# A change to a kernel

A Trainium2 kernel in raw Bass. Each change is traced through the code before it is run; then its result is given, and at the end why.

## The inputs

From the reference program:

~~~python
kernel_name = 'mk_flamingo_gated_d1_seqx_r4_2a80f2'
~~~

The reference program's inputs, by name, type and shape:

~~~text
x: float32 [4, 512, 512]
itok_BxS_13_99985: int32 [4, 512]
ctx_2048: float32 [4, 512, 512]
g_xattn: float32 [1]
g_ffn: float32 [1]
L0_ffn_gate_w: float32 [2048, 512]
L0_ffn_gate_b: float32 [2048]
L0_ffn_val_w: float32 [2048, 512]
L0_ffn_val_b: float32 [2048]
L0_ffn_out_w: float32 [512, 2048]
L0_ffn_out_b: float32 [512]
~~~

## The kernel

This version passes the check below. Parts that the changes do not touch are left out, as marked.

~~~python
import concourse.bass as bass
from concourse import mybir
from contextlib import ExitStack
def gated_block(nc, x, token_ids, ctx_w, g_xattn, g_ffn, gate_w, gate_b, val_w, val_b, out_w, out_b, out):
    f32, f16, bf16 = mybir.dt.float32, mybir.dt.float16, mybir.dt.bfloat16
    i32, u32 = mybir.dt.int32, mybir.dt.uint32
    ALU, ACT, AX = mybir.AluOpType, mybir.ActivationFunctionType, mybir.AxisListType
    P = 128
    B, S, D = x.shape
    N = B * S
    E = ctx_w.shape[0]
    H = gate_w.shape[0]
    KD = D // P
    TILES = N // P
    UNITS = TILES + E - 1
    COLS = N // P
    PER_EXPERT = 25000 // E
    HC = H // D
    G = H // P
    EPS = 1e-5
# ... lines 21 to 30 stand in the diff
    tok_v = token_ids.rearrange("b (q c) -> (b q) c", c=COLS)
    x1_rows = nc.dram_tensor("x1_rows", (N, ROW), f32, kind="Internal").ap()
    ctx = ExitStack()
    with ctx:
        def sb(name, shape, dt):
            return ctx.enter_context(nc.sbuf_tensor(name, shape, dt))
        def sem(name):
            return ctx.enter_context(nc.semaphore(name))
        raw = sb("raw", [P, 3 * G, D], f32)
        raw_flat = raw[:, :, :].rearrange("p g d -> p (g d)")
        tern = sb("tern", [P, 3 * G, D], bf16)
        w_hi = sb("w_hi", [P, E * KD, D], f16)
        w_lo = sb("w_lo", [P, E * KD, D], f16)
        xg = sb("xg", [P, XG, D], f32)
        h_sb = sb("h_sb", [P, D], f32)
        silu_sb = sb("silu_sb", [P, D], f32)
        gu_sb = sb("gu_sb", [P, D], f32)
        turned = sb("turned", [P, 4, D], f16)
        hT_hi, hT_lo, guT_hi, guT_lo = (turned[:, i, :] for i in range(4))
        x1_sb = sb("x1_sb", [P, 2, ROW], f32)
        sign_sb = sb("sign_sb", [P, 2, 2 * D], bf16)
        ident32 = sb("ident32", [P, P], f32)
        ident16 = sb("ident16", [P, P], bf16)
        ones32 = sb("ones32", [P, P], f32)
        ones16 = sb("ones16", [P, P], bf16)
# ... lines 56 to 62 stand in the diff
        mean_var = sb("mean_var", [P, 2], f32)
        rstd = sb("rstd", [P, 1], f32)
        bn6 = sb("bn6", [P, 2, 6], f32)
        halves = sb("halves", [P, 2], f32)
        magic = sb("magic", [P, 2], f32)
# ... lines 68 to 74 stand in the diff
        gam_sum = sb("gam_sum", [P, 3], f32)
        var_eps = sb("var_eps", [P, 2], f32)
        one = sb("one", [P, 1], f32)
# ... lines 78 to 106 stand in the diff
            at[0] += n
            return v if dt == f32 else v.bitcast(dt)
        bias_g, bias_v, bias_o = area(H), area(H), area(D)
        g_pre = area(2 * D).rearrange("p (b d) -> p b d", b=2)
        s_post = area(2 * D).rearrange("p (b d) -> p b d", b=2)
        v_pre = area(2 * D).rearrange("p (b d) -> p b d", b=2)
        x1_in = area(XG * ROW).rearrange("p (b d) -> p b d", b=XG)
        z = area(2 * H).rearrange("p (b d) -> p b d", b=2)
        xn = area(D)
        assert at[0] <= G * D * 2
# ... lines 117 to 122 left out
        y_out = area(2 * D).rearrange("p (b d) -> p b d", b=2)
        sc = area(16 * TILES).rearrange("p (t k) -> p t k", k=16)
        assert at[0] <= 3 * G * D
        bank = [ctx.enter_context(nc.psum_tensor(f"bank{i}", [P, D], f32)) for i in range(8)]
        hT_ps, a_ps, guT_ps, y_ps = bank[0:4]
# ... lines 128 to 135 stand in the diff
        o_ps = bank[7]
        tok_loaded, gates_loaded = sem("tok_loaded"), sem("gates_loaded")
        ctx_loaded = [sem(f"ctx_loaded{e}") for e in range(E)]
# ... lines 139 to 145 stand in the diff
        scattered = [sem(f"scattered{n}") for n in range(2)]
        rstd_made = sem("rstd_made")
        unit_bn, unit_aggr, x1_bn, x1_stats, eps_added, x1_ready = (
            sem("unit_bn"), sem("unit_aggr"), sem("x1_bn"), sem("x1_stats"), sem("eps_added"), sem("x1_ready"))
        h_made, hT_done, hThi_made, hTlo_made = sem("h_made"), sem("hT_done"), sem("hThi_made"), sem("hTlo_made")
        a_done, silu_made, gu_made = sem("a_done"), sem("silu_made"), sem("gu_made")
        guT_done, guThi_made, guTlo_made = sem("guT_done"), sem("guThi_made"), sem("guTlo_made")
        y_done, x1_made = sem("y_done"), sem("x1_made")
        abs_summed, gam_done, gam_step, gam_made = sem("abs_summed"), sem("gam_done"), sem("gam_step"), sem("gam_made")
        rounded, signed, wT_done, wT_kept = sem("rounded"), sem("signed"), sem("wT_done"), sem("wT_kept")
        bias_loaded = sem("bias_loaded")
        x1_loaded = [sem(f"x1_loaded{n}") for n in range(XG)]
        xn_made, x_step, xs_made, xq_made, xi_made, xiT_done, xiT_kept = (
            sem("xn_made"), sem("x_step"), sem("xs_made"), sem("xq_made"), sem("xi_made"), sem("xiT_done"), sem("xiT_kept"))
        g_done, v_done, g_made, v_made, s_made, z_made = (
            sem("g_done"), sem("v_done"), sem("g_made"), sem("v_made"), sem("s_made"), sem("z_made"))
        zmax_made, z_step, zs_made, zq_made, zi_made, ziT_done, ziT_kept = (
            sem("zmax_made"), sem("z_step"), sem("zs_made"), *([sem(f"{name}{half}") for half in range(2)] for name in (
                "zq_made", "zi_made", "ziT_done", "ziT_kept")))
        xs2_made, zs2_made, outgam_made = sem("xs2_made"), sem("zs2_made"), sem("outgam_made")
        o_done, o_made, biased, stored = sem("o_done"), sem("o_made"), sem("biased"), [sem("stored0"), sem("stored1")]
        block = ctx.enter_context(nc.Block())
        def flat(ap):
            return ap.rearrange("p a b -> p (a b)")
        @block.sync
        def _(sp):
            sp.dma_start(tok[:, :], tok_v).then_inc(tok_loaded, 16)
# ... lines 173 to 186 stand in the diff
            sp.dma_start(bias_o, out_b.partition_broadcast(P)).then_inc(bias_loaded, 16)
            for n in range(2):
                sp.wait_ge(scattered[n], 16 * ((UNITS + 1 - n) // 2))
            for t in range(XG):
                sp.dma_start(x1_in[:, t, :], x1_rows[t * P:(t + 1) * P, :]).then_inc(x1_loaded[t], 16)
            with sp.Fori(0, TILES // XG - 1) as r:
                for n in range(XG):
                    t = r * XG + n
                    sp.wait_ge(o_made, t + 1)
                    sp.dma_start(out_rows[bass.ds(t * P, P), :], y_out[:, n % 2, :]).then_inc(stored[n % 2], 16)
                    sp.dma_start(x1_in[:, n, :], x1_rows[bass.ds(t * P + XG * P, P), :]).then_inc(x1_loaded[n], 16)
            for t in range(TILES - XG, TILES):
                sp.wait_ge(o_made, t + 1)
                sp.dma_start(out_rows[t * P:(t + 1) * P, :], y_out[:, t % 2, :]).then_inc(stored[t % 2], 16)
            for n in range(2):
# ... lines 202 to 209 stand in the diff
            pool.wait_ge(consts_made, 1)
            nc.gpsimd.affine_select(out=before16[:, :], in_=before16[:, :], compare_op=ALU.is_gt, fill=0.0,
                                    base=0, pattern=[[1, P]], channel_multiplier=-1).then_inc(consts16, 1)
            nc.gpsimd.memset(ident32[:, :], 0.0).then_inc(consts_made, 1)
# ... lines 214 to 228 stand in the diff
                nc.gpsimd.indirect_dma_start(
# ... lines 230 to 235 stand in the diff
                    in_=x1_sb[:, j % 2, :], in_offset=None, bounds_check=N - 1, oob_is_err=False,
                ).then_inc(scattered[j % 2], 16)
            eps_adds = [0]
            def rstd_of(var, to, kind, stats, n, made):
                pool.wait_ge(stats, n + 1)
# ... lines 241 to 243 left out
                nc.gpsimd.tensor_tensor(eps, var, halves[:, 1:2], ALU.add).then_inc(eps_added, 1)
                eps_adds[0] += 1
                pool.wait_ge(eps_added, eps_adds[0])
                nc.gpsimd.tensor_tensor(to, eps, halves[:, 0:1], ALU.pow).then_inc(made, 1)
# ... lines 248 to 252 left out
            def round_pair(p):
                m = p // (G // 2)
                if p % (G // 2) == 0:
                    pool.wait_ge(gam_made, m + 1)
                    for q in range(4):
# ... lines 258 to 266 stand in the diff
            for j in range(UNITS + 2):
                if j + 2 < UNITS:
                    unit_rstd(j + 2)
# ... lines 270 to 276 stand in the diff
                    round_pair(2 * (j + 1 - W_SLOT) + 1)
            def zi_free(u):
# ... lines 279 to 285 stand in the diff
                                        ALU.add, ALU.mult).then_inc(zi_made[half], 1)
            def z_chunk(t, c):
                pool.wait_ge(s_made, HC * t + c + 1)
                pool.wait_ge(v_made, HC * t + c + 1)
                nc.gpsimd.tensor_tensor(flat(z[:, bass.ds(t % 2, 1), c * D:(c + 1) * D]), s_post[:, c % 2, :],
                                        v_pre[:, c % 2, :], ALU.mult).then_inc(z_made, 1)
            def add_bias(t):
                pool.wait_ge(xn_made, t + 1)
                v = flat(x1_in[:, bass.ds(t % XG, 1), 0:D])
                nc.gpsimd.tensor_tensor(v, v, bias_o, ALU.add).then_inc(biased, 1)
            pool.wait_ge(z_step, 1)
            def slot(t, before=True, before2=True, after=True, unit=True):
                if unit:
                    z_chunk(t, 0)
                if after:
                    add_bias(t + 1)
                if unit:
                    z_chunk(t, 1)
                if before2:
                    zi_free(t - 1)
                if unit:
                    z_chunk(t, 2)
                if before:
                    unshift_z(t, 0)
                if unit:
                    z_chunk(t, 3)
                if before:
                    unshift_z(t, 1)
# ... lines 314 to 318 left out
            slot(TILES - 1, after=False)
            slot(TILES, after=False, unit=False)
        @block.tensor
        def _(pe):
            pe.wait_ge(consts16, 3)
            pe.wait_ge(mask_made, 1)
            mask_flat = flat(mask[:, :, :])
            nc.tensor.matmul(prefix_ps, before16[:, :], mask_flat, start=True, stop=False)
            for s in range(1, COLS + 1):
                last = nc.tensor.matmul(prefix_ps[:, s * E:], ones16[:, :], mask_flat[:, 0:(COLS + 1 - s) * E],
                                        start=False, stop=(s == COLS))
            last.then_inc(prefix_done, 1)
            def ctx_group(n):
                e, kd = n // KD, n % KD
                if n == 0:
# ... lines 334 to 363 stand in the diff
            def turn_gu(j):
                pe.wait_ge(gu_made, j + 1)
                for k in range(KD):
                    last = nc.tensor.transpose(guT_ps[:, k * P:(k + 1) * P], gu_sb[:, k * P:(k + 1) * P], ident32[:, :])
                last.then_inc(guT_done, 1)
            def turn_pair(p, b, first=False):
                pe.wait_ge(signed, p + 1)
                if not first:
                    pe.wait_ge(wT_kept, p - 1)
                for i in range(2):
                    for k in range(KD):
# ... lines 375 to 386 stand in the diff
                    for b in range(2):
                        turn_pair(2 * (j - W_SLOT - 1) + b, b, first_pairs)
                if before:
                    pe.wait_ge(guTlo_made, j)
# ... lines 391 to 411 stand in the diff
            for b in range(2):
                turn_pair(PAIRS - 2 + b, b)
            def turn_x(t):
                pe.wait_ge(xi_made, t + 1)
                for k in range(KD):
                    last = nc.tensor.transpose(xiT_ps[:, k * P:(k + 1) * P], xi[:, k * P:(k + 1) * P], ident16[:, :])
                last.then_inc(xiT_done, 1)
            def gate_val(t, c, start=False):
                n = HC * t + c
                for m, (ps, made, done) in enumerate(((g_ps, g_made, g_done), (v_ps, v_made, v_done))):
                    if not (start and c < 2):
                        pe.wait_ge(made, n - 1)
                    for k in range(KD):
                        rhs = tern[:, m * G + c * KD:m * G + (c + 1) * KD, k * P:(k + 1) * P]
                        last = nc.tensor.matmul(ps[c % 2][:, :].rearrange("p (a b) -> p a b", b=P),
                                                flat(xiT[:, bass.ds(t % 2, 1), k * P:(k + 1) * P]), rhs, start=(k == 0), stop=(k == KD - 1))
                    last.then_inc(done, 1)
            def turn_z(t, half):
                pe.wait_ge(zi_made[half], t + 1)
                for k in range(G // 2):
                    c = half * H // 2 + k * P
                    last = nc.tensor.transpose(ziT_ps[half][:, k * P:(k + 1) * P], zi[:, c:c + P], ident16[:, :])
                last.then_inc(ziT_done[half], 1)
            def down(t, half, start=False):
# ... lines 436 to 438 left out
                for k in range(half * G // 2, (half + 1) * G // 2):
                    last = nc.tensor.matmul(o_ps[:, :], ziT[:, k, :], tern[:, 2 * G + k, :],
                                            start=(k == 0), stop=(k == G - 1))
                if half == 1:
                    last.then_inc(o_done, 1)
            def ffn_slot(t, unit=True, before=True, after=True, start=False, start_down=False):
# ... lines 445 to 456 left out
                if before:
                    down(t - 2, 1)
                if after:
                    turn_x(t + 1)
                if unit:
                    gate_val(t, 3)
            pe.wait_ge(wT_kept, PAIRS)
            turn_x(0)
            ffn_slot(0, before=False, start=True)
            ffn_slot(1, before=False)
            ffn_slot(2, start_down=True)
            with pe.Fori(3, TILES - 1) as t:
                ffn_slot(t)
            ffn_slot(TILES - 1, after=False)
            for t in (TILES, TILES + 1):
# ... lines 472 to 484 stand in the diff
            def silu(j):
                act.wait_ge(a_done, j + 1)
                nc.scalar.activation(silu_sb[:, :], a_ps[:, :], ACT.Silu, scale=1 / (H_SCALE * W_SCALE)).then_inc(silu_made, 1)
# ... lines 488 to 511 stand in the diff
                if unit:
                    silu(j)
                if after:
                    h_hi(j + 1)
# ... lines 516 to 528 stand in the diff
            def x_round(t):
                act.wait_ge(xs_made, t + 1)
                nc.scalar.activation(xq, xn, ACT.Identity, scale=flat(sc[:, bass.ds(t, 1), 2:3]),
                                     bias=magic[:, 0:1]).then_inc(xq_made, 1)
            def x_unshift(t, start=False):
# ... lines 534 to 536 left out
                nc.scalar.activation(xi, xq, ACT.Identity, bias=magic[:, 1:2]).then_inc(xi_made, 1)
            def x_keep(t):
                act.wait_ge(xiT_done, t + 1)
                nc.scalar.activation(flat(xiT[:, bass.ds(t % 2, 1), :]), xiT_ps, ACT.Copy).then_inc(xiT_kept, 1)
            def z_round(t, half, start=False):
# ... lines 542 to 545 left out
                nc.scalar.activation(zq[:, a:b], flat(z[:, bass.ds(t % 2, 1), a:b]), ACT.Identity,
                                     scale=flat(sc[:, bass.ds(t, 1), 12:13]), bias=magic[:, 0:1]).then_inc(zq_made[half], 1)
            def silu_gate(t, c, start=False):
# ... lines 549 to 552 left out
                nc.scalar.activation(s_post[:, c % 2, :], g_pre[:, c % 2, :], ACT.Silu).then_inc(s_made, 1)
            def z_keep(t, half):
                act.wait_ge(ziT_done[half], t + 1)
                nc.scalar.activation(flat(ziT[:, half * G // 2:(half + 1) * G // 2, :]), ziT_ps[half], ACT.Copy).then_inc(ziT_kept[half], 1)
# ... lines 557 to 583 left out
            with act.Fori(2, TILES - 1) as t:
                ffn_slot(t)
            ffn_slot(TILES - 1, after=False)
            ffn_slot(TILES, unit=False, after=False)
            ffn_slot(TILES + 1, unit=False, before=False, after=False)
        @block.vector
        def _(dve):
            steps = [0]
            def then(ins):
                steps[0] += 1
                ins.then_inc(route_step, 1)
                dve.wait_ge(route_step, steps[0])
            v = nc.vector
# ... lines 597 to 647 stand in the diff
            def norm(j):
                dve.wait_ge(rstd_made, j + 1)
                v.tensor_scalar(h_sb[:, :], unit_rows(j), mean_var[:, 0:1], rstd[:, 0:1],
                                ALU.subtract, ALU.mult).then_inc(h_made, 1)
            def unit_stats(j):
                dve.wait_ge(gathered[j % XG], j // XG * 16 + 16)
# ... lines 654 to 658 left out
            def h_low(j):
                dve.wait_ge(hThi_made, j + 1)
                v.scalar_tensor_tensor(hT_lo, hT_ps[:, :], H_SCALE, hT_hi, ALU.mult, ALU.subtract).then_inc(hTlo_made, 1)
            def gu(j):
                dve.wait_ge(silu_made, j + 1)
                v.scalar_tensor_tensor(gu_sb[:, :], a_ps[:, :], 1 / (H_SCALE * W_SCALE), silu_sb[:, :],
                                       ALU.mult, ALU.mult).then_inc(gu_made, 1)
            def gu_low(j):
                dve.wait_ge(guThi_made, j + 1)
                v.scalar_tensor_tensor(guT_lo, guT_ps[:, :], GU_SCALE, guT_hi, ALU.mult, ALU.subtract).then_inc(guTlo_made, 1)
            def x1(j):
# ... lines 670 to 672 left out
                v.scalar_tensor_tensor(x1_sb[:, j % 2, 0:D], y_ps[:, :], y_scale[:, 0:1], xg[:, j % XG, :],
                                       ALU.mult, ALU.add).then_inc(x1_made, 1)
                dve.wait_ge(x1_made, j + 1)
                v.bn_stats(bn6[:, 1, :], x1_sb[:, j % 2, 0:D]).then_inc(x1_bn, 1)
            def x1_aggr(j):
                dve.wait_ge(x1_bn, j + 1)
                v.bn_aggr(x1_sb[:, j % 2, MEAN:ROW], bn6[:, 1, :]).then_inc(x1_stats, 1)
            def keep_pair(p, b):
                dve.wait_ge(wT_done, p + 1)
# ... lines 682 to 706 stand in the diff
                if j >= 2:
                    x1_aggr(j - 2)
                if j < UNITS:
                    gu(j)
                if j + 1 < UNITS:
                    h_low(j + 1)
                if j + 2 < UNITS:
                    unit_stats(j + 2)
                if 0 <= j - W_SLOT - 1 < PAIRS // 2:
                    for b in range(2):
                        keep_pair(2 * (j - W_SLOT - 1) + b, b)
                if j + 2 < UNITS:
# ... lines 719 to 726 stand in the diff
            def col(t, k, w=1):
                return flat(sc[:, bass.ds(t, 1), k:k + w])
            def tile_rows(t):
                return flat(x1_in[:, bass.ds(t % XG, 1), 0:D])
            def tile_norm(t, start=False):
                if not start:
                    dve.wait_ge(xq_made, t)
                of = bass.ds(t % XG, 1)
                v.tensor_scalar(xn, tile_rows(t), flat(x1_in[:, of, MEAN:MEAN + 1]), flat(x1_in[:, of, RSTD:RSTD + 1]),
                                ALU.subtract, ALU.mult).then_inc(xn_made, 1)
            def x_max(t):
                dve.wait_ge(xn_made, t + 1)
                v.tensor_reduce(col(t, 0), xn, AX.X, ALU.max, apply_absolute_value=True).then_inc(x_step, 1)
            def x_gamma(t):
                dve.wait_ge(x_step, 2 * t + 1)
                v.tensor_scalar(col(t, 1), col(t, 0), 1e-5, 1 / QMAX, ALU.max, ALU.mult).then_inc(x_step, 1)
            def x_scales(t):
                dve.wait_ge(x_step, 2 * t + 2)
                v.reciprocal(col(t, 2), col(t, 1)).then_inc(xs_made, 1)
                v.tensor_scalar(col(t, 3, 2), gam[:, 0:2], col(t, 1), None, ALU.mult).then_inc(xs2_made, 1)
            def pre_gate(t, c, start=False):
# ... lines 748 to 753 left out
                v.scalar_tensor_tensor(g_pre[:, c % 2, :], g_ps[c % 2][:, :], col(t, 3), bias_g[:, c * D:(c + 1) * D],
                                       ALU.mult, ALU.add).then_inc(g_made, 1)
            def pre_val(t, c, start=False):
# ... lines 757 to 760 left out
                v.scalar_tensor_tensor(v_pre[:, c % 2, :], v_ps[c % 2][:, :], col(t, 4), bias_v[:, c * D:(c + 1) * D],
                                       ALU.mult, ALU.add).then_inc(v_made, 1)
# ... lines 763 to 766 left out
            def z_max_all(t):
                dve.wait_ge(zmax_made, HC * t + HC)
                v.tensor_reduce(col(t, 9), col(t, 5, 4), AX.X, ALU.max).then_inc(z_step, 1)
            def z_gamma(t):
                dve.wait_ge(z_step, 2 * t + 2)
                v.tensor_scalar(col(t, 11), col(t, 9), 1e-5, 1 / QMAX, ALU.max, ALU.mult).then_inc(z_step, 1)
# ... lines 773 to 856 left out
~~~

## The check

Each version is built for the chip and then run in the instruction-level simulator with its race detector on. The run must end, and the outputs must be finite and agree with the reference within bounds. A version can fail by a data race, a semaphore race, a deadlock, NaN or inf, wrong values, a read of memory that it has not written, or a refusal by the build. The simulator fills memory that was never written with NaN and refuses most reads of bytes that still belong to an earlier tile.

## Change 1, to the kernel above

~~~diff
--- before.py
+++ after.py
@@ -21,10 +21,12 @@
     MAGIC = 12582912.0
     H_SCALE, W_SCALE, GU_SCALE = 64.0, 256.0, 4.0
     QMAX = 127.0
+    CEIL = MAGIC * P
     OFF = 2 * N
     XG = 4
     MEAN, RSTD, ROW = D, D + 1, D + 2
     W_SLOT = 8
+    GAMMA_SLOT = (4, 8, 12)
     PAIRS = 3 * G // 2
     x_rows = x.rearrange("b s d -> (b s) d")
     out_rows = out.rearrange("b s d -> (b s) d")
@@ -56,7 +58,6 @@
         before16 = sb("before16", [P, P], bf16)
         mask = sb("mask", [P, COLS + 1, E], bf16)
         tok = sb("tok", [P, COLS], i32)
-        perm_sb = sb("perm_sb", [P, 3 * UNITS], f32)
         gather_at = sb("gather_at", [P, UNITS], u32)
         scatter_at = sb("scatter_at", [P, UNITS], u32)
         expert_row = sb("expert_row", [1, UNITS], i32)
@@ -68,7 +69,7 @@
         gates = sb("gates", [P, 2], f32)
         tanh_g = sb("tanh_g", [P, 2], f32)
         y_scale = sb("y_scale", [P, 1], f32)
-        abs_sum = sb("abs_sum", [P, 12], f32)
+        abs_sum = sb("abs_sum", [P, PAIRS], f32)
         gam = sb("gam", [P, 3], f32)
         inv_gam = sb("inv_gam", [P, 3], f32)
         out_gam = sb("out_gam", [P, 1], f32)
@@ -78,29 +79,23 @@
         route = h_sb[:, :]
         ge = route[:, 0:3 * COLS].rearrange("p (k c) -> p k c", k=3)
         tokf = route[:, 48:64]
-        tiles_of = route[:, 64:68]
-        tiles_raw = route[:, 68:72]
-        tile_base = route[:, 72:76]
-        base = route[:, 76:80]
+        ceiled = route[:, 64:68]
+        raised = route[:, 68:72]
+        base = route[:, 72:76]
         place = route[:, 80:144].rearrange("p (c e) -> p c e", e=E)
         place_m = route[:, 144:208].rearrange("p (c e) -> p c e", e=E)
         slot_f = route[:, 208:224]
         unit_a = route[:, 224:240]
         unit_f = route[:, 240:256]
         row_f = route[:, 256:272]
-        inv = route[:, 272:272 + UNITS]
-        inv2 = route[:, 300:300 + UNITS]
-        scat_f = route[:, 330:330 + UNITS]
-        perm_f = route[:, 360:360 + UNITS]
+        absent = route[:, 272:272 + UNITS]
         exp_f = route[:, 390:390 + 3 * UNITS].rearrange("p (k u) -> p k u", k=3)
         iotas = gu_sb[:, :]
-        iota_col = iotas[:, 0:P]
-        iota_row = iotas[:, P:P + 1]
-        iota_off = iotas[:, P + 1:P + 2]
-        iota_c = iotas[:, 160:160 + COLS]
-        row_hot = turned[:, :, :].rearrange("p a b -> p (a b)").bitcast(bf16).rearrange("p (c r) -> p c r", r=P)
-        unit_hot = silu_sb[:, :].bitcast(bf16)[:, 0:COLS * 3 * UNITS].rearrange(
-            "p (c k u) -> p c k u", c=COLS, k=3)
+        iota_unit = iotas[:, 0:UNITS]
+        iota_id = iotas[:, 32:32 + COLS]
+        iota_col = iotas[:, 64:128].bitcast(f16)
+        row_hot = turned[:, :, :].rearrange("p a b -> p (a b)").rearrange("p (c r) -> p c r", r=P)
+        unit_hot = silu_sb[:, 0:COLS * UNITS].bitcast(f16).rearrange("p (k c u) -> p k c u", k=2, c=COLS)
         at = [0]
         def area(n, dt=f32):
             v = raw_flat[:, at[0]:at[0] + n]
@@ -128,8 +123,9 @@
         wT_ps = [bank[4][:, :].bitcast(bf16), bank[5][:, :].bitcast(bf16)]
         small = bank[6]
         prefix_ps = small[:, 0:(COLS + 1) * E]
-        perm_ps = small[:, 128:128 + 3 * UNITS]
+        perm_ps = small[:, 128:128 + UNITS]
         gam_ps = bank[7]
+        ctx_bank = [bank[n] for n in (2, 3, 4, 5, 1, 7)]
         g_ps, v_ps = bank[0:2], bank[2:4]
         ziT_ps = wT_ps
         xiT_ps = bank[6][:, :].bitcast(bf16)[:, 0:D]
@@ -139,7 +135,9 @@
         raw_loaded = [sem(f"raw_loaded{n}") for n in range(12)]
         consts_made, consts32, consts16 = sem("consts_made"), sem("consts32"), sem("consts16")
         mask_made, prefix_done, hot_made, perm_done = sem("mask_made"), sem("prefix_done"), sem("hot_made"), sem("perm_done")
-        route_step, indices_made = sem("route_step"), sem("indices_made")
+        route_step, gather_ready, scatter_ready, experts_ready = (
+            sem("route_step"), sem("gather_ready"), sem("scatter_ready"), sem("experts_ready"))
+        unit_hot_made, silu_first = sem("unit_hot_made"), sem("silu_first")
         ctxT_done, whi_made, wlo_made = sem("ctxT_done"), sem("whi_made"), sem("wlo_made")
         tanh_made, yscale_made = sem("tanh_made"), sem("yscale_made")
         gathered = [sem(f"gathered{n}") for n in range(XG)]
@@ -173,14 +171,23 @@
             for e in range(E):
                 sp.dma_start(raw[:, 2 * G + KD * e:2 * G + KD * (e + 1), :],
                              ctx_w[e, :, :].rearrange("(c p) d -> p c d", p=P)).then_inc(ctx_loaded[e], 16)
-            for n, w in enumerate((gate_w, val_w)):
-                for q in range(4):
+            sp.dma_start(gates[:, 0:1], g_xattn.partition_broadcast(P)).then_inc(gates_loaded, 16)
+            sp.dma_start(gates[:, 1:2], g_ffn.partition_broadcast(P)).then_inc(gates_loaded, 16)
+            for q in range(XG):
+                sp.wait_ge(gathered[q], 16)
+            for n in range(12):
+                if n >= XG:
+                    sp.wait_ge(gathered[n % XG], 16 * (n // XG + 1))
+                m, q = n // 4, n % 4
+                if m < 2:
+                    w = (gate_w, val_w)[m]
                     rows = w[q * 4 * P:(q + 1) * 4 * P, :].rearrange("(g p) d -> p g d", p=P)
-                    sp.dma_start(raw[:, n * G + 4 * q:n * G + 4 * q + 4, :], rows).then_inc(raw_loaded[4 * n + q], 16)
-            sp.wait_ge(ctxT_done, E * KD)
-            for q in range(4):
-                cols = out_w[q * P:(q + 1) * P, :].rearrange("p (g m) -> p g m", m=P)
-                sp.dma_start(raw[:, 2 * G:3 * G, q * P:(q + 1) * P], cols).then_inc(raw_loaded[8 + q], 16)
+                    sp.dma_start(raw[:, m * G + 4 * q:m * G + 4 * q + 4, :], rows).then_inc(raw_loaded[n], 16)
+                else:
+                    if q == 0:
+                        sp.wait_ge(ctxT_done, E * KD)
+                    cols = out_w[q * P:(q + 1) * P, :].rearrange("p (g m) -> p g m", m=P)
+                    sp.dma_start(raw[:, 2 * G:3 * G, q * P:(q + 1) * P], cols).then_inc(raw_loaded[n], 16)
             sp.wait_ge(signed, G)
             sp.dma_start(bias_g, gate_b.partition_broadcast(P)).then_inc(bias_loaded, 16)
             sp.dma_start(bias_v, val_b.partition_broadcast(P)).then_inc(bias_loaded, 16)
@@ -202,8 +209,7 @@
                 sp.wait_ge(stored[n], 16 * TILES // 2)
         @block.gpsimd
         def _(pool):
-            nc.gpsimd.dma_start(gates[:, 0:1], g_xattn.partition_broadcast(P)).then_inc(gates_loaded, 16)
-            nc.gpsimd.dma_start(gates[:, 1:2], g_ffn.partition_broadcast(P)).then_inc(gates_loaded, 16)
+            nc.gpsimd.memset(one[:, :], 1.0).then_inc(consts32, 1)
             nc.gpsimd.memset(mask[:, COLS, :], 0.0).then_inc(consts16, 1)
             nc.gpsimd.memset(ones16[:, :], 1.0).then_inc(consts16, 1)
             nc.gpsimd.memset(before16[:, :], 1.0).then_inc(consts_made, 1)
@@ -214,15 +220,15 @@
             pool.wait_ge(consts_made, 2)
             nc.gpsimd.affine_select(out=ident32[:, :], in_=ident32[:, :], compare_op=ALU.not_equal, fill=1.0,
                                     base=0, pattern=[[-1, P]], channel_multiplier=1).then_inc(consts_made, 1)
+            for ap, pattern, first, step in ((iota_unit, [[P, UNITS]], 0, 0), (iota_id, [[1, COLS]], 1, COLS),
+                                             (iota_col, [[1, P]], 0, 0)):
+                nc.gpsimd.iota(ap, pattern=pattern, base=first, channel_multiplier=step,
+                               allow_small_or_imprecise_dtypes=True).then_inc(consts32, 1)
+            for ap, value in ((halves[:, 0:1], -0.5), (halves[:, 1:2], EPS),
+                              (magic[:, 0:1], MAGIC), (magic[:, 1:2], -MAGIC), (ones32[:, :], 1.0)):
+                nc.gpsimd.memset(ap, value).then_inc(consts32, 1)
             pool.wait_ge(consts_made, 3)
             nc.gpsimd.tensor_copy(ident16[:, :], ident32[:, :]).then_inc(consts16, 1)
-            for ap, pattern, first, step in ((iota_col, [[1, P]], 0, 0), (iota_row, [[0, 1]], 0, 1),
-                                             (iota_off, [[0, 1]], OFF, 1), (iota_c, [[1, COLS]], 0, 0)):
-                nc.gpsimd.iota(ap, pattern=pattern, base=first, channel_multiplier=step,
-                               allow_small_or_imprecise_dtypes=True).then_inc(consts32, 1)
-            for ap, value in ((ones32[:, :], 1.0), (halves[:, 0:1], -0.5), (halves[:, 1:2], EPS),
-                              (magic[:, 0:1], MAGIC), (magic[:, 1:2], -MAGIC), (one[:, :], 1.0)):
-                nc.gpsimd.memset(ap, value).then_inc(consts32, 1)
             def gather(j):
                 if j >= XG:
                     pool.wait_ge(x1_made, j - XG + 1)
@@ -230,6 +236,8 @@
                     out=xg[:, j % XG, :], out_offset=None, in_=x_rows,
                     in_offset=bass.IndirectOffsetOnAxis(ap=gather_at[:, j:j + 1], axis=0)).then_inc(gathered[j % XG], 16)
             def scatter(j):
+                if j == 0:
+                    pool.wait_ge(scatter_ready, 1)
                 pool.wait_ge(x1_ready, j + 1)
                 nc.gpsimd.indirect_dma_start(
                     out=x1_rows, out_offset=bass.IndirectOffsetOnAxis(ap=scatter_at[:, j:j + 1], axis=0),
@@ -258,9 +266,9 @@
                         pool.wait_ge(raw_loaded[4 * m + q], 16)
                 w = flat(raw[:, 2 * p:2 * p + 2, :])
                 nc.gpsimd.tensor_scalar(w, w, inv_gam[:, m:m + 1], magic[:, 0:1], ALU.mult, ALU.add).then_inc(rounded, 1)
-            pool.wait_ge(consts32, 10)
-            pool.wait_ge(indices_made, 3)
-            for j in range(3):
+            pool.wait_ge(consts32, 9)
+            pool.wait_ge(gather_ready, 1)
+            for j in range(XG):
                 gather(j)
             for j in range(2):
                 unit_rstd(j)
@@ -270,7 +278,7 @@
                 if j >= 2:
                     x1_rstd(j - 2)
                     scatter(j - 2)
-                if j + 3 < UNITS:
+                if XG <= j + 3 < UNITS:
                     gather(j + 3)
                 if W_SLOT <= j + 1 < W_SLOT + PAIRS // 2:
                     round_pair(2 * (j + 1 - W_SLOT))
@@ -279,7 +287,7 @@
                 for half in range(2):
                     pool.wait_ge(ziT_done[half], u)
             def unshift_z(u, half):
-                pool.wait_ge(consts32, 10)
+                pool.wait_ge(consts32, 9)
                 pool.wait_ge(zq_made[half], u)
                 a, b = half * H // 2, (half + 1) * H // 2
                 nc.gpsimd.tensor_scalar(zi[:, a:b], zq[:, a:b], magic[:, 1:2], one[:, 0:1],
@@ -334,30 +342,33 @@
                     pe.wait_ge(consts_made, 3)
                 if kd == 0:
                     pe.wait_ge(ctx_loaded[e], 16)
-                if n >= 4:
-                    pe.wait_ge(wlo_made, n - 3)
+                if n >= len(ctx_bank):
+                    pe.wait_ge(wlo_made, n - len(ctx_bank) + 1)
                 for c in range(KD):
-                    last = nc.tensor.transpose(bank[n % 4][:, c * P:(c + 1) * P],
+                    last = nc.tensor.transpose(ctx_bank[n % len(ctx_bank)][:, c * P:(c + 1) * P],
                                                raw[:, 2 * G + KD * e + c, kd * P:(kd + 1) * P], ident32[:, :])
                 last.then_inc(ctxT_done, 1)
             for n in range(4):
                 ctx_group(n)
-            pe.wait_ge(hot_made, 2)
+            pe.wait_ge(unit_hot_made, 1)
             for c in range(COLS):
-                last = nc.tensor.matmul(perm_ps, row_hot[:, c, :], unit_hot[:, c, :, :].rearrange("p k u -> p (k u)"),
+                pe.wait_ge(hot_made, c + 1)
+                last = nc.tensor.matmul(perm_ps, row_hot[:, c, :], unit_hot[:, 1, c, :],
                                         start=(c == 0), stop=(c == COLS - 1))
             last.then_inc(perm_done, 1)
-            for n in range(4, E * KD):
+            for n in range(4, E * KD - 2):
                 ctx_group(n)
             def turn_h(j):
                 pe.wait_ge(h_made, j + 1)
                 for k in range(KD):
                     last = nc.tensor.transpose(hT_ps[:, k * P:(k + 1) * P], h_sb[:, k * P:(k + 1) * P], ident32[:, :])
                 last.then_inc(hT_done, 1)
-            def product(acc, hi, lo, j):
+            def product(acc, hi, lo, j, wlo=None):
                 e4 = pe.value_load(expert_row[0:1, bass.ds(j, 1)], min_val=0, max_val=(E - 1) * KD)
-                for k in range(KD):
-                    for i, (a, w) in enumerate(((hi, w_hi), (hi, w_lo), (lo, w_hi))):
+                for i, (a, w) in enumerate(((hi, w_hi), (lo, w_hi), (hi, w_lo))):
+                    if i == 2 and wlo is not None:
+                        pe.wait_ge(wlo_made, wlo)
+                    for k in range(KD):
                         last = nc.tensor.matmul(acc[:, :], a[:, k * P:(k + 1) * P], flat(w[:, bass.ds(e4 + k, 1), :]),
                                                 start=(k == 0 and i == 0), stop=(k == KD - 1 and i == 2))
                 return last
@@ -375,12 +386,12 @@
                         c = i * D + k * P
                         last = nc.tensor.transpose(wT_ps[b][:, c:c + P], sign_sb[:, b, c:c + P], ident16[:, :])
                 last.then_inc(wT_done, 1)
-            def slot(j, before=True, unit=True, after=True, pairs=False, first_pairs=False):
+            def slot(j, before=True, unit=True, after=True, pairs=False, first_pairs=False, wlo=None):
                 if before:
                     turn_gu(j - 1)
                 if unit:
                     pe.wait_ge(hTlo_made, j + 1)
-                    product(a_ps, hT_hi, hT_lo, j).then_inc(a_done, 1)
+                    product(a_ps, hT_hi, hT_lo, j, wlo).then_inc(a_done, 1)
                 if after:
                     turn_h(j + 1)
                 if pairs:
@@ -391,21 +402,29 @@
                     if not (isinstance(j, int) and j == 1):
                         pe.wait_ge(x1_made, j - 1)
                     product(y_ps, guT_hi, guT_lo, j - 1).then_inc(y_done, 1)
-            pe.wait_ge(wlo_made, E * KD)
+            def sum_gamma(m):
+                pe.wait_ge(abs_summed, G // 2 * (m + 1))
+                pe.wait_ge(consts32, 9)
+                if m:
+                    pe.wait_ge(gam_made, m)
+                of = slice(G // 2 * m, G // 2 * (m + 1))
+                nc.tensor.matmul(gam_ps[:, of], ones32[:, :], abs_sum[:, of], start=True, stop=True).then_inc(gam_done, 1)
             turn_h(0)
-            pe.wait_ge(indices_made, 3)
-            for j in range(W_SLOT + 1):
-                slot(j, before=(j > 0))
-                if j in (2, 4, 6):
-                    m = j // 2 - 1
-                    pe.wait_ge(abs_summed, 4 * (m + 1))
-                    pe.wait_ge(consts32, 10)
-                    if m:
-                        pe.wait_ge(gam_made, m)
-                    nc.tensor.matmul(gam_ps[:, 4 * m:4 * m + 4], ones32[:, :], abs_sum[:, 4 * m:4 * m + 4],
-                                     start=True, stop=True).then_inc(gam_done, 1)
+            for n in range(E * KD - 2, E * KD):
+                ctx_group(n)
+            pe.wait_ge(whi_made, E * KD)
+            pe.wait_ge(wlo_made, 11)
+            pe.wait_ge(experts_ready, 1)
+            slot(0, before=False, wlo=E * KD)
+            for j in range(1, W_SLOT + 1):
+                slot(j)
+                if j in GAMMA_SLOT:
+                    sum_gamma(GAMMA_SLOT.index(j))
             slot(W_SLOT + 1, pairs=True, first_pairs=True)
-            with pe.Fori(W_SLOT + 2, UNITS - 1) as j:
+            with pe.Fori(W_SLOT + 2, GAMMA_SLOT[2] + 1) as j:
+                slot(j, pairs=True)
+            sum_gamma(2)
+            with pe.Fori(GAMMA_SLOT[2] + 1, UNITS - 1) as j:
                 slot(j, pairs=True)
             slot(UNITS - 1, after=False, pairs=True)
             slot(UNITS, unit=False, after=False, pairs=True)
@@ -472,13 +491,13 @@
                 ffn_slot(t, unit=False, after=False)
         @block.scalar
         def _(act):
-            act.wait_ge(gates_loaded, 32)
-            nc.scalar.activation(tanh_g[:, :], gates[:, :], ACT.Silu).then_inc(tanh_made, 1)
-            act.wait_ge(tanh_made, 1)
-            nc.scalar.activation(tanh_g[:, :], gates[:, :], ACT.Tanh).then_inc(tanh_made, 1)
-            for n in range(E * KD):
+            act.wait_ge(consts32, 1)
+            nc.scalar.activation(tanh_g[:, 0:1], one[:, :], ACT.Silu).then_inc(silu_first, 1)
+            def w_high(n):
                 act.wait_ge(ctxT_done, n + 1)
-                nc.scalar.activation(w_hi[:, n, :], bank[n % 4][:, :], ACT.Copy, scale=W_SCALE).then_inc(whi_made, 1)
+                nc.scalar.activation(w_hi[:, n, :], ctx_bank[n % len(ctx_bank)][:, :], ACT.Copy, scale=W_SCALE).then_inc(whi_made, 1)
+            for n in range(E * KD - 2):
+                w_high(n)
             def h_hi(j):
                 act.wait_ge(hT_done, j + 1)
                 nc.scalar.activation(hT_hi, hT_ps[:, :], ACT.Copy, scale=H_SCALE).then_inc(hThi_made, 1)
@@ -488,24 +507,28 @@
             def gu_hi(j):
                 act.wait_ge(guT_done, j + 1)
                 nc.scalar.activation(guT_hi, guT_ps[:, :], ACT.Copy, scale=GU_SCALE).then_inc(guThi_made, 1)
-            def sum_abs(n):
-                act.wait_ge(raw_loaded[n], 16)
-                if n >= 8:
+            def sum_abs(p):
+                if p < G:
+                    act.wait_ge(raw_loaded[p // 2], 16)
+                elif p == G:
                     for q in range(4):
                         act.wait_ge(raw_loaded[8 + q], 16)
-                if n:
-                    act.wait_ge(abs_summed, n)
-                nc.scalar.activation(sign_sb[:, :, :].rearrange("p a b -> p (a b)"), flat(raw[:, 4 * n:4 * n + 4, :]), ACT.Abs,
-                                     accum_out=abs_sum[:, n:n + 1]).then_inc(abs_summed, 1)
+                if p:
+                    act.wait_ge(abs_summed, p)
+                nc.scalar.activation(flat(tern[:, 2 * p:2 * p + 2, :]), flat(raw[:, 2 * p:2 * p + 2, :]), ACT.Abs,
+                                     accum_out=abs_sum[:, p:p + 1]).then_inc(abs_summed, 1)
             def sign_pair(p, b, first=False):
                 act.wait_ge(rounded, p + 1)
-                if first:
-                    act.wait_ge(abs_summed, 12)
-                else:
+                if not first:
                     act.wait_ge(wT_done, p - 1)
                 nc.scalar.activation(sign_sb[:, b, :], flat(raw[:, bass.ds(2 * p, 2), :]), ACT.Sign,
                                      bias=magic[:, 1:2]).then_inc(signed, 1)
             h_hi(0)
+            for n in range(E * KD - 2, E * KD):
+                w_high(n)
+            act.wait_ge(gates_loaded, 32)
+            act.wait_ge(silu_first, 1)
+            nc.scalar.activation(tanh_g[:, :], gates[:, :], ACT.Tanh).then_inc(tanh_made, 1)
             def slot(j, before=True, unit=True, after=True, pairs=False, first_pairs=False):
                 if before:
                     gu_hi(j - 1)
@@ -516,13 +539,11 @@
                 if pairs:
                     for b in range(2):
                         sign_pair(2 * (j - W_SLOT) + b, b, first_pairs)
-            for j in range(W_SLOT):
-                slot(j, before=(j > 0))
-                if j < 6:
-                    sum_abs(2 * j)
-                    sum_abs(2 * j + 1)
-            slot(W_SLOT, pairs=True, first_pairs=True)
-            with act.Fori(W_SLOT + 1, UNITS - 1) as j:
+            for j in range(PAIRS // 2):
+                slot(j, before=(j > 0), pairs=(j >= W_SLOT), first_pairs=(j == W_SLOT))
+                sum_abs(2 * j)
+                sum_abs(2 * j + 1)
+            with act.Fori(PAIRS // 2, UNITS - 1) as j:
                 slot(j, pairs=True)
             slot(UNITS - 1, after=False, pairs=True)
             slot(UNITS, unit=False, after=False, pairs=True)
@@ -597,51 +618,45 @@
             dve.wait_ge(tok_loaded, 16)
             then(v.tensor_copy(tokf, tok[:, :]))
             for k in range(1, E):
-                then(v.tensor_scalar(ge[:, k - 1, :], tokf, float(PER_EXPERT * k), None, ALU.is_ge))
-            then(v.tensor_scalar(mask[:, 0:COLS, 0], ge[:, 0, :], -1.0, 1.0, ALU.mult, ALU.add))
+                last = v.tensor_scalar(ge[:, k - 1, :], tokf, float(PER_EXPERT * k), None, ALU.is_ge)
+            then(last)
+            v.tensor_scalar(mask[:, 0:COLS, 0], ge[:, 0, :], -1.0, 1.0, ALU.mult, ALU.add)
             for k in range(1, E - 1):
-                then(v.tensor_tensor(mask[:, 0:COLS, k], ge[:, k - 1, :], ge[:, k, :], ALU.subtract))
+                v.tensor_tensor(mask[:, 0:COLS, k], ge[:, k - 1, :], ge[:, k, :], ALU.subtract)
             v.tensor_copy(mask[:, 0:COLS, E - 1], ge[:, E - 2, :]).then_inc(mask_made, 1)
+            v.memset(base[:, 0:1], 0.0)
             dve.wait_ge(prefix_done, 1)
-            dve.wait_ge(consts16, 1)
-            then(v.tensor_scalar(tiles_raw, prefix_ps[:, COLS * E:(COLS + 1) * E], 1 / P, (P - 1) / (2 * P), ALU.mult, ALU.add))
-            then(v.tensor_scalar(tiles_of, tiles_raw, MAGIC, MAGIC, ALU.add, ALU.subtract))
-            then(v.memset(tile_base[:, 0:1], 0.0))
+            then(v.tensor_scalar(raised, prefix_ps[:, COLS * E:(COLS + 1) * E], (P - 1) / 2, CEIL, ALU.add, ALU.add))
+            then(v.tensor_scalar(ceiled, raised, -CEIL, None, ALU.add))
             for k in range(1, E):
-                then(v.tensor_tensor(tile_base[:, k:k + 1], tile_base[:, k - 1:k], tiles_of[:, k - 1:k], ALU.add))
-            then(v.tensor_scalar(base, tile_base, float(P), None, ALU.mult))
+                then(v.tensor_tensor(base[:, k:k + 1], base[:, k - 1:k], ceiled[:, k - 1:k], ALU.add))
             then(v.tensor_tensor(place, prefix_ps[:, 0:COLS * E].rearrange("p (c e) -> p c e", e=E),
                                  base.unsqueeze(1).broadcast_to([P, COLS, E]), ALU.add))
             then(v.tensor_tensor(place_m, place, mask[:, 0:COLS, :], ALU.mult))
             then(v.tensor_reduce(slot_f, place_m, AX.X, ALU.add))
-            then(v.tensor_scalar(unit_a, slot_f, 1 / P, (P - 1) / (2 * P), ALU.mult, ALU.subtract))
-            then(v.tensor_scalar(unit_f, unit_a, MAGIC, MAGIC, ALU.add, ALU.subtract))
-            then(v.scalar_tensor_tensor(row_f, unit_f, -float(P), slot_f, ALU.mult, ALU.add))
-            dve.wait_ge(consts32, 10)
-            v.tensor_tensor(row_hot, iota_col.unsqueeze(1).broadcast_to([P, COLS, P]),
-                            row_f.unsqueeze(2).broadcast_to([P, COLS, P]), ALU.is_equal).then_inc(hot_made, 1)
-            then(v.tensor_tensor(unit_hot[:, :, 0, :], iota_col[:, 0:UNITS].unsqueeze(1).broadcast_to([P, COLS, UNITS]),
-                                 unit_f.unsqueeze(2).broadcast_to([P, COLS, UNITS]), ALU.is_equal))
-            then(v.tensor_scalar(unit_hot[:, :, 1, :], unit_hot[:, :, 0, :], iota_row, None, ALU.mult))
-            v.tensor_tensor(unit_hot[:, :, 2, :], unit_hot[:, :, 0, :],
-                            iota_c.unsqueeze(2).broadcast_to([P, COLS, UNITS]), ALU.mult).then_inc(hot_made, 1)
-            then(v.tensor_scalar(exp_f[:, 0, :], iota_col[:, 0:UNITS], tile_base[:, 1:2], None, ALU.is_ge))
+            then(v.tensor_scalar(unit_a, slot_f, -(P - 1) / 2, CEIL, ALU.add, ALU.add))
+            then(v.tensor_scalar(unit_f, unit_a, -CEIL, None, ALU.add))
+            then(v.tensor_tensor(row_f, slot_f, unit_f, ALU.subtract))
+            dve.wait_ge(consts32, 9)
+            for c in range(COLS):
+                v.tensor_scalar(row_hot[:, c, :], iota_col, row_f[:, c:c + 1], None, ALU.is_equal).then_inc(hot_made, 1)
+                if c == 0:
+                    then(v.tensor_tensor(unit_hot[:, 0, :, :], iota_unit.unsqueeze(1).broadcast_to([P, COLS, UNITS]),
+                                         unit_f.unsqueeze(2).broadcast_to([P, COLS, UNITS]), ALU.is_equal))
+                    v.tensor_tensor(unit_hot[:, 1, :, :], unit_hot[:, 0, :, :],
+                                    iota_id.unsqueeze(2).broadcast_to([P, COLS, UNITS]), ALU.mult).then_inc(unit_hot_made, 1)
+            dve.wait_ge(perm_done, 1)
+            v.tensor_scalar(gather_at[:, :], perm_ps, -1.0, 0.0, ALU.add, ALU.max).then_inc(gather_ready, 1)
+            then(v.tensor_scalar(absent, perm_ps, 0.5, float(OFF), ALU.is_lt, ALU.mult))
+            v.scalar_tensor_tensor(scatter_at[:, :], perm_ps, -1.0, absent, ALU.add, ALU.add).then_inc(scatter_ready, 1)
+            then(v.tensor_scalar(exp_f[:, 0, :], iota_unit, base[:, 1:2], None, ALU.is_ge))
             for k in range(2, E):
-                then(v.scalar_tensor_tensor(exp_f[:, k - 1, :], iota_col[:, 0:UNITS], tile_base[:, k:k + 1],
+                then(v.scalar_tensor_tensor(exp_f[:, k - 1, :], iota_unit, base[:, k:k + 1],
                                             exp_f[:, k - 2, :], ALU.is_ge, ALU.add))
-            v.tensor_scalar(expert_row[:, :], exp_f[0:1, E - 2, :], float(KD), None, ALU.mult).then_inc(indices_made, 1)
-            dve.wait_ge(perm_done, 1)
-            then(v.tensor_copy(perm_sb[:, :], perm_ps))
-            count, perm_p, perm_c = (perm_sb[:, k * UNITS:(k + 1) * UNITS] for k in range(3))
-            then(v.scalar_tensor_tensor(perm_f, perm_p, float(COLS), perm_c, ALU.mult, ALU.add))
-            v.tensor_copy(gather_at[:, :], perm_f).then_inc(indices_made, 1)
-            then(v.tensor_scalar(inv, count, -1.0, 1.0, ALU.mult, ALU.add))
-            then(v.tensor_scalar(inv2, inv, iota_off, None, ALU.mult))
-            then(v.tensor_tensor(scat_f, inv2, perm_f, ALU.add))
-            v.tensor_copy(scatter_at[:, :], scat_f).then_inc(indices_made, 1)
+            v.tensor_scalar(expert_row[:, :], exp_f[0:1, E - 2, :], float(KD), None, ALU.mult).then_inc(experts_ready, 1)
             def w_low(n):
                 dve.wait_ge(whi_made, n + 1)
-                v.scalar_tensor_tensor(w_lo[:, n, :], bank[n % 4][:, :], W_SCALE, w_hi[:, n, :],
+                v.scalar_tensor_tensor(w_lo[:, n, :], ctx_bank[n % len(ctx_bank)][:, :], W_SCALE, w_hi[:, n, :],
                                        ALU.mult, ALU.subtract).then_inc(wlo_made, 1)
             def unit_rows(j):
                 return flat(xg[:, bass.ds(j % XG, 1), :])
@@ -682,25 +697,28 @@
                 v.tensor_copy(flat(tern[:, 2 * p:2 * p + 2, :]), wT_ps[b]).then_inc(wT_kept, 1)
             def gamma(m):
                 dve.wait_ge(gam_done, m + 1)
-                v.tensor_reduce(gam_sum[:, m:m + 1], gam_ps[:, 4 * m:4 * m + 4], AX.X, ALU.add).then_inc(gam_step, 1)
+                v.tensor_reduce(gam_sum[:, m:m + 1], gam_ps[:, G // 2 * m:G // 2 * (m + 1)], AX.X, ALU.add).then_inc(gam_step, 1)
                 dve.wait_ge(gam_step, 2 * m + 1)
                 v.tensor_scalar(gam[:, m:m + 1], gam_sum[:, m:m + 1], 1 / (H * D), 1e-5, ALU.mult, ALU.max).then_inc(gam_step, 1)
                 dve.wait_ge(gam_step, 2 * m + 2)
                 v.reciprocal(inv_gam[:, m:m + 1], gam[:, m:m + 1]).then_inc(gam_made, 1)
-            for n in range(8):
+            for n in range(4):
                 w_low(n)
             unit_stats(0)
-            for n in range(8, 12):
+            for n in range(4, 6):
                 w_low(n)
             norm(0)
+            for n in range(6, 9):
+                w_low(n)
             unit_stats(1)
-            for n in range(12, E * KD):
+            w_low(9)
+            h_low(0)
+            norm(1)
+            for n in range(10, E * KD):
                 w_low(n)
-            dve.wait_ge(tanh_made, 2)
+            dve.wait_ge(tanh_made, 1)
             v.tensor_scalar(y_scale[:, :], tanh_g[:, 0:1], 1 / (GU_SCALE * W_SCALE), None, ALU.mult).then_inc(yscale_made, 1)
             dve.wait_ge(yscale_made, 1)
-            h_low(0)
-            norm(1)
             for j in range(UNITS + 1):
                 if j >= 1:
                     gu_low(j - 1)
@@ -719,8 +737,8 @@
                     norm(j + 2)
                 if j >= 1:
                     x1(j - 1)
-                if j in (2, 4, 6):
-                    gamma(j // 2 - 1)
+                if j in GAMMA_SLOT:
+                    gamma(GAMMA_SLOT.index(j))
             x1_aggr(UNITS - 1)
             for b in range(2):
                 keep_pair(PAIRS - 2 + b, b)
~~~

### Trace

1. Hunks in order.
- Constants: CEIL = 12582912·128, GAMMA_SLOT (4, 8, 12).
- SBUF: perm_sb removed, abs_sum [P,24].
- Aliases: route views in h_sb; iota_unit, iota_id and f16 iota_col in gu_sb; f16 row_hot in turned; f16 unit_hot in silu_sb.
- PSUM: perm_ps is 19 columns of bank 6; ctx_bank is banks 2,3,4,5,1,7.
- Semaphores: indices_made is split in three; unit_hot_made and silu_first are new.
- SP: gates loads arrive, weight loads wait on gathered.
- Pool: `one` first, iotas and memsets before ident16, consts32 total 9, four early gathers, scatter_ready.
- PE: ctx groups over six banks with two after turn_h(0), product order, sum_gamma.
- ACT: first Silu, w_high, sum_abs into tern over 24 pairs.
- DVE: routing arithmetic, start order, gamma slots.

2. Shapes. tokf has 16 columns, so COLS=16, N=2048, TILES=16. With E=4, UNITS=19; D=512, KD=4, G=16, PAIRS=24. row_hot is 4·512 = 2048 = 16·128 f16. unit_hot is 304 f32 = 608 f16 = 2·16·19. iota_col is 64 f32 = 128 f16. The route views 64:68, 68:72, 72:76, 272:291 and 390:447 are disjoint. SBUF shrinks: 228 bytes go, 48 come.

3. Does the rounding with CEIL hold? CEIL = 1.5·2^30, where an fp32 step is 128. `raised` = count+63.5+CEIL: count 0 gives 63.5, rounding to 0; 128 gives 191.5, to 128; 129 gives 192.5, to 256. No ties occur. `unit_a` = slot−63.5+CEIL: slot 0 goes to 0, 127 gives 63.5 and goes to 0, 128 goes to 128. row_f stays in 0..127, iota_unit counts 128·u, and base is in rows. All units agree.

4. Are ids exact in f16? iota_id is 1+16p+c, at most 2048, and f16 holds every integer to 2048. Each (row, unit) sums at most one token. Absent gives 0: gather_at = max(−1,0)=0, scatter_at = −1+4096 = 4095, above N−1, dropped. A present token gets its id. The max precedes the u32 conversion. Only one PSUM input appears in each instruction; f16 outputs go to SBUF.

5. DVE writes that lost their waits: ge[0] and ge[1], mask columns 0..2, memset of base[0]. Each is followed by a later DVE instruction whose increment is waited for: `then(last)`, mask_made for PE, and `then(raised)` before base[0] is read. VectorE is strict FIFO, and the kernel already orders mask column 3 against place_m that way. The dropped consts16 wait concerned zeros that only PE reads, and PE waits for 3.

6. consts. consts32: one (1), three iotas (4), five memsets (9). Waits of 1 and 9 match. ident16 now comes after all nine, so a wait on consts32 no longer covers it. Is its first reader, turn_pair(0), ordered? It waits signed 1, after rounded 1, a Pool instruction issued after the copy and complete only when all eight cores are; each core works in order. That chain covers it. ident32 readers wait consts_made 3.

7. Bank 6. DVE reads prefix_ps in `raised` and `place`; PE writes perm_ps only after unit_hot_made and hot_made 1, both later on DVE. hot_made reaches 16, one per c. DVE reads perm_ps after perm_done. No conflict arises.

8. ctx groups. Group n waits wlo_made n−5 from n=6, the group that last used its bank. DVE order: w_low 0–3, stats 0, 4–5, norm(0), 6–8, stats 1, 9, h_low(0), norm(1), 10–15. PE reaches group 13 needing wlo 8 (w_low 7), before h_low(0). turn_h(0) uses bank 0, outside ctx_bank, and waits h_made 1. ACT does w_high 0–13, then h_hi(0). Groups 14 and 15 need wlo 9 and 10, both before h_low(0). No cycle appears.

9. slot(0) writes bank 1, last held by group 10; `pe.wait_ge(wlo_made, 11)` covers w_low(10). The first w_lo read follows the wait for 16. start falls on (i=0,k=0), stop on (i=2,k=3). Bank 2 (turn_gu(0)), bank 3 and bank 7 are touched only after that 16. turn_h(1) waits h_made 2; norm(1) follows h_low(0), so bank 0 and h_sb are free.

10. Aliases. h_hi(0) writes turned after hT_done, which PE issues after the perm matmuls. silu(0) writes silu_sb after a_done. norm(0) overwrites route after rstd_made, whose cause is later on DVE than expert_row. gu(0) overwrites the iotas on DVE after their last reader. value_load follows experts_ready; gathers follow gather_ready, scatter(0) scatter_ready.

11. Does SP waiting on gathers close a cycle? n=4 needs gathered[0]≥32, gather(4), x1_made 1. n=11 needs gathered[3]≥48, gather(11), x1_made 8. ACT in slot 8 stops in sum_abs(16) for raw_loaded[11], but has already done gu_hi(7), silu(8), h_hi(9). sign_pair(0) there needs Pool trip 7, whose gam_made 1 comes from DVE trip 4. x1(7) in DVE trip 8 needs y_done 8, gu(8), h_low(9), stats 10 (gather(10), Pool trip 7) and rstd of unit 10, which Pool computes in trip 8 before gather(11). All are available, so gather(11) goes, and the load follows. Each gather on a slot is issued only after the previous one on it was consumed, so no mixed increments meet a wait.

12. Gamma. sum_gamma(0) after slot 4 needs abs_summed 8, made in ACT trip 3. sum_gamma(1) after slot 8 needs 16, trip 7. sum_gamma(2) after slot 12 needs 24, trip 11. DVE gamma in trips 4, 8, 12 waits these. PE slot 12 needs wT_kept 6, from DVE trip 11, and signed 8, from ACT trip 11. Pool's round_pair(8) in trip 11 uses gam_made 2, round_pair(16) in trip 15 uses gam_made 3. PE loops cover 10–12 and 13–17, then 18, 19; ACT covers 0–11, 12–17, 18, 19.

13. sum_abs writes tern[2p:2p+2]. keep_pair(p) writes the same bytes after wT_done, signed, rounded, gam_made and the abs_summed of its third. sum_abs(p) reads raw pair p before round_pair changes it, by the same chain. sign_sb now has no Abs writer, so the dropped wait for 12 is not needed. raw_loaded[p//2] is the right load; the last third waits for all four. SP waits ctxT_done 16 before overwriting ctx rows.

14. tanh_g: Silu reads `one` after consts32 1; Tanh waits silu_first and gates_loaded 32; DVE waits tanh_made 1. The left-out lines could hold old counts; none is visible.

15. Weighing: no fault is found. The riskiest new dependency is ACT's sum_abs(16) behind the gathers, closed by silu(8) and h_hi(9) standing before it. The riskiest new access is the early product into bank 1, closed by `pe.wait_ge(wlo_made, 11)`. The forecast is that the version passes.

Verdict before the run: it passes the check (chance of passing: 86 in 100).

### Result

The version passed the check.

## Why change 1 passed

A near version failed with a data race:

~~~text
PsumBankConflict: PSUM bank conflict (core 0): PE WRITE(bank1) and the earlier DVE READ(bank1) both use PSUM bank 1, partitions 0-31, and nothing orders them: the earlier instruction is DVE instruction #65 and engine PE is only synchronized with DVE instructions through #61.
[cut]
~~~

From that version to this one:

~~~diff
--- before.py
+++ after.py
@@ -126,5 +126,5 @@
         perm_ps = small[:, 128:128 + UNITS]
         gam_ps = bank[7]
-        ctx_bank = [bank[n] for n in (1, 2, 3, 4, 5, 7)]
+        ctx_bank = [bank[n] for n in (2, 3, 4, 5, 1, 7)]
         g_ps, v_ps = bank[0:2], bank[2:4]
         ziT_ps = wT_ps
@@ -414,4 +414,5 @@
                 ctx_group(n)
             pe.wait_ge(whi_made, E * KD)
+            pe.wait_ge(wlo_made, 11)
             pe.wait_ge(experts_ready, 1)
             slot(0, before=False, wlo=E * KD)
~~~

The weak place is the first write of `slot(0)` into `a_ps`, which is `bank[1]`, while `w_low` on DVE still reads transposed context weights. The product now starts before all low parts are made; the wait for `wlo=E * KD` comes only at `i == 2`.

With `(2, 3, 4, 5, 1, 7)`, bank 1 holds groups 4 and 10. `pe.wait_ge(wlo_made, 11)` waits for `w_low(10)`, its last DVE reader. `pe.wait_ge(whi_made, E * KD)` covers the ACT reads.

In the near version bank 1 came first and held groups 0, 6 and 12. PE's latest DVE facts were `wlo_made` 10, from group 15, and `hTlo_made` 1. After `h_low(0)` DVE issues `norm(1)`, then `w_low(10)`, `w_low(11)` and `w_low(12)`. That fits the message: #61 is likely `h_low(0)` and #65 likely `w_low(12)`, four instructions later.

The rule, in the message and in the Trainium skill's PSUM page, is that two engines' accesses to one bank and quadrant must be ordered. That page reports PSUM_COLLISION for such overlaps on the chip; the near version there is not run. Its matmul could also overwrite values that `w_low(12)` had not yet read.

The trace in hindsight. Step 9 decided it. It named group 10 as bank 1's last holder and closed the write with `pe.wait_ge(wlo_made, 11)`. It also placed the first uses of banks 2, 3 and 7 after the wait for 16. Step 15 ranked this as the riskiest new access, and the near version's message confirms that choice.

The recount agrees on the `CEIL` step of 128, the largest id 2048, `consts32` at 9, group 15 needing `wlo_made` 10, `gather(11)` needing `x1_made` 8, and `abs_summed` 8, 16 and 24 from ACT trips 3, 7 and 11.

The pass settles, for the simulator, the doubt about a cycle through SP's `gathered` waits and step 14's doubt about old counts in left-out lines.

To carry over. When a change lets PE start a product before another engine has finished reading staging banks, list which groups land in the product's bank under the new rotation. Then check that PE waits for the last reader of that bank, not just for the latest count some earlier group needed.
